# A change to a kernel

A Trainium2 kernel in Tile. Each change is traced through the code before it is run; then its result is given, and at the end why.

## The inputs

From the reference program:

~~~python
kernel_name = 'mk_hybrid_d1_jaxref_r4_ed8cb4'
~~~

The reference program's inputs, by name, type and shape:

~~~text
L0_attn_a_u: float32 [2, 2048, 256]
L0_attn_a_W_in: float32 [1288, 256]
L0_attn_a_conv_w: float32 [768, 4]
L0_attn_a_conv_b: float32 [768]
L0_attn_a_dt_bias: float32 [8]
L0_attn_a_A_log: float32 [8]
L0_attn_a_D: float32 [8]
L0_attn_a_norm_w: float32 [512]
L0_attn_a_W_out: float32 [256, 512]
L0_attn_b_w_qkv: float32 [3072, 256]
L0_attn_b_w_out: float32 [256, 1024]
L0_attn_b_ln_w: float32 [256]
L0_attn_b_ln_b: float32 [256]
L0_ffn_Wr: float32 [8, 256]
L0_ffn_br: float32 [8]
L0_ffn_Wl1: float32 [8, 256, 1024]
L0_ffn_bl1: float32 [8, 1024]
L0_ffn_Wl2: float32 [8, 512, 256]
L0_ffn_bl2: float32 [8, 256]
L0_ffn_biases_N: float32 [8]
~~~

## The kernel

This version passes the check below. Parts that the changes do not touch are left out, as marked.

~~~python
from contextlib import ExitStack
import concourse.bass as bass
import concourse.tile as tile
from concourse import mybir
from concourse.masks import make_identity
from concourse._compat import with_exitstack
F32 = mybir.dt.float32
AF = mybir.ActivationFunctionType
ALU = mybir.AluOpType
AX = mybir.AxisListType
P = 128
DM = 256
KD = DM // P
NB, L = 2, 2048
GT = 4
TG = GT * P
NS = L // TG
EPS = 1e-5
DI = 512
NH, HD = 8, 64
DS = 128
NC = (DI + 2 * DS) // P
KC = 4
AH, AD = 16, 64
AW = AH * AD
NA = AW // P
NE, FH = 8, 512
NHT = FH // P
NT = NB * L
TT = 2 * P
NPT = 2 * NT // TT
NHF = NE - 1
NTT = NPT + NHF
I32 = mybir.dt.int32
# ... lines 35 to 59 left out
):
    nc = tc.nc
    const = ctx.enter_context(tc.tile_pool(name="const", bufs=1))
    xpool = ctx.enter_context(tc.tile_pool(name="x", bufs=1))
    rt1 = ctx.enter_context(tc.tile_pool(name="rt1", bufs=1))
    rt2 = ctx.enter_context(tc.tile_pool(name="rt2", bufs=2))
    fe = ctx.enter_context(tc.tile_pool(name="fe", bufs=2))
    ctx.enter_context(tc.manual_schedule(engines={mybir.EngineType.SP}))
    lnp = ctx.enter_context(tc.tile_pool(name="ln", bufs=2))
    ps = ctx.enter_context(tc.tile_pool(name="ps", bufs=2, space=bass.MemoryType.PSUM))
    def bank(tag, name):
        return ps.tile([P, 512], F32, tag=tag, name=name)
    order = [(b, s) for s in range(NS) for b in range(NB)]
    xg = {}
    def flat(ap):
        return ap.rearrange("b l d -> (b l) d")
    def x_rows(ap, b, s):
        r = b * L + s * TG
        return ap[r : r + TG, :].rearrange("(t p) d -> p t d", p=P)
    def o_rows(ap, b, s):
        r = order.index((b, s)) * TG
        return ap[r : r + TG, :].rearrange("(t p) d -> p t d", p=P)
    def load_x(b, s, rows, more=None):
        n = (s * NB + b) % (6 if more else 4)
        pool = xpool if n < 4 else more
        xg[b, s] = pool.tile([P, GT, DM], F32, tag=f"x{n}", name=f"x{b}{s}", bufs=1)
        nc.sync.dma_start(xg[b, s], rows)
    ident = const.tile([P, P], F32, name="ident")
    make_identity(nc, ident)
    ones = const.tile([P, P], F32, name="ones")
    nc.gpsimd.memset(ones, 1.0)
    tri = const.tile([P, P], F32, name="tri")
# ... lines 92 to 94 left out
    low = const.tile([P, P], F32, name="low")
# ... lines 96 to 98 left out
    mid = const.tile([P, P], F32, name="mid")
    nc.vector.tensor_scalar(mid, tri, tri[:, P // 2 - 1 : P // 2], None, ALU.subtract)
    before = const.tile([P, NE, NE], F32, name="before")
# ... lines 102 to 104 left out
        pattern=[[1, NE], [-1, NE]],
        compare_op=ALU.is_gt,
        fill=0.0,
        base=0,
        channel_multiplier=0,
    )
    mhalf = const.tile([P, GT], F32, name="mhalf")
    nc.gpsimd.memset(mhalf, -0.5)
    load_x(*order[0], x_rows(flat(u), *order[0]))
    ssm_w = tc.tile_pool(name="ssm_w", bufs=1)
    ssm_wp = ssm_w.__enter__()
    w_in_sb = ssm_wp.tile([P, KD, w_in.shape[1]], F32, name="w_in_sb")
    nc.sync.dma_start(w_in_sb, w_in.rearrange("(k p) e -> p k e", p=P))
    def load_const(name, shape, src):
        t = const.tile(shape, F32, name=name)
        nc.sync.dma_start(t, src)
        return t
# ... lines 122 to 129 left out
    w_out_sb = ssm_wp.tile([P, DI // P, DM], F32, name="w_out_sb")
# ... lines 131 to 136 left out
    def count(name, shape, pattern, base=0, mult=0):
        t = const.tile(shape, F32, name=name)
        nc.gpsimd.iota(t, pattern, base=base, channel_multiplier=mult, allow_small_or_imprecise_dtypes=True)
        return t
    region = count("region", [P, NE], [[NT, NE]], base=-1)
    token = const.tile([P, NT // P], I32, name="token")
    nc.gpsimd.iota(token, [[P, NT // P]], base=0, channel_multiplier=1)
    nth = count("nth", [P, NTT], [[1, NTT]])
    steps = count("steps", [P, NT // P], [[P, NT // P]])
    expert = count("expert", [P, NE], [[1, NE]])
    fulls = count("fulls", [P, NT // TT - 1], [[TT, NT // TT - 1]], base=TT - 1)
    nr = (NE * NT + TT) // P
    lane = fe.tile([P, nr], I32, tag="xT", name="lane")
    nc.gpsimd.iota(lane, [[1, nr]], base=0, channel_multiplier=nr)
    nc.vector.tensor_scalar(lane, lane, TT - 1, None, ALU.bitwise_and)
    empty = fe.tile([P, nr, 2], F32, tag="gT", name="empty", bufs=1)
    nc.gpsimd.memset(empty, 0.0)
    nc.vector.tensor_scalar(lane, lane, NT, None, ALU.bitwise_or)
    nc.vector.tensor_copy(empty[:, :, 0].bitcast(I32), lane)
    zero = fe.tile([P, 2, DM], F32, tag="y", name="zero")
    nc.gpsimd.memset(zero, 0.0)
    class Aside:
        def __init__(self):
            self.waiting = []
        def add(self, steps):
            self.waiting.append(steps)
        def step(self, n=1):
            while n and self.waiting:
                try:
                    next(self.waiting[0])
                    n -= 1
                except StopIteration:
                    self.waiting.pop(0)
        def rest(self):
            while self.waiting:
                self.step()
    aside = Aside()
    def layernorm(x, name):
        st = lnp.tile([P, GT, 6], F32, tag="st", name=f"st_{name}")
        mv = lnp.tile([P, GT, 2], F32, tag="mv", name=f"mv_{name}")
        for t in range(GT):
            nc.vector.bn_stats(st[:, t, :], x[:, t, :])
            nc.vector.bn_aggr(mv[:, t, :], st[:, t, :])
        yield
        rs = lnp.tile([P, GT], F32, tag="rs", name=f"rs_{name}")
        nc.vector.tensor_scalar(rs, mv[:, :, 1], EPS, None, ALU.add)
        nc.gpsimd.tensor_tensor(rs, rs, mhalf, ALU.pow)
        yield
        xn = lnp.tile([P, GT, DM], F32, tag="xn", name=f"xn_{name}")
        for t in range(GT):
            nc.vector.tensor_scalar(
                xn[:, t, :], x[:, t, :], mv[:, t, 0:1], rs[:, t : t + 1], ALU.subtract, ALU.mult
            )
        return xn
    def transpose_group(dst, xn, name, scale=None, bias=None):
        for k in range(KD):
            pt = bank("T", f"pt_{name}_{k}")
            for t in range(GT):
                nc.tensor.transpose(pt[:, t * P : (t + 1) * P], xn[:, t, k * P : (k + 1) * P], ident)
            if scale is None:
                nc.scalar.copy(dst[:, k, :], pt)
            else:
                nc.scalar.activation(
                    dst[:, k, :], pt, AF.Identity, bias=bias[:, k : k + 1], scale=scale[:, k : k + 1]
                )
    def apart(i, group, reason):
        tc.declare_no_dep(i.ins, group=group, reason=reason)
        tc.add_to_no_dep_group(group, i.ins)
    class Experts:
        def __init__(self, name, acc):
            self.name, self.acc = name, acc
            self.seq, self.ts, self.tabs, self.next = [], {}, {}, [0, 0, 0]
            self.table = tc.dram_tile([(NE * NT + TT), 2], F32, name=f"table_{name}")
            self.xnd = tc.dram_tile([NT + TT, DM], F32, name=f"xnd_{name}")
            nc.sync.dma_start(self.table.rearrange("(p r) c -> p r c", p=P), empty)
            for to in (self.xnd, acc):
                nc.sync.dma_start(to[NT:, :].rearrange("(h p) d -> p h d", p=P), zero)
            self.off = rt2.tile([P, NE], F32, tag=f"off{name}", name=f"off0_{name}")
            nc.gpsimd.tensor_copy(self.off, region)
            self.pay = const.tile([P, NT // P, 2, 2], F32, name=f"pay_{name}")
            nc.gpsimd.tensor_copy(
                self.pay[:, :, :, 0].bitcast(I32), token.unsqueeze(2).to_broadcast([P, NT // P, 2])
            )
            self.taken = rt2.tile([P, NE], F32, tag=f"taken{name}", name=f"taken_{name}")
            nc.gpsimd.memset(self.taken, 0.0)
        def prepare(self, b, s, tag):
            name = self.name
            nm = f"{name}{b}{s}"
            x = xg[b, s]
            nc.sync.dma_start(o_rows(self.acc, b, s), x)
            xn = yield from layernorm(x, nm)
            nc.sync.dma_start(o_rows(self.xnd, b, s), xn)
            yield
            xT = rt2.tile([P, KD, TG], F32, tag="rxT", name=f"rxT_{nm}", bufs=1)
            transpose_group(xT, xn, nm)
            pr = bank(tag, f"pr_{nm}")
            for t in range(GT):
                for k in range(KD):
# ... lines 235 to 243 left out
            sc = rt2.tile(gn, F32, tag="sc", name=f"sc_{nm}")
# ... lines 245 to 250 left out
            se = rt2.tile(gn, F32, tag="se", name=f"se_{nm}")
            nc.vector.tensor_tensor(se, sc, bias_sb.unsqueeze(1).to_broadcast(gn), ALU.add)
            gt = rt2.tile(gnn, F32, tag="gt", name=f"gt_{nm}")
            eq = rt2.tile(gnn, F32, tag="eq", name=f"eq_{nm}", bufs=1)
# ... lines 255 to 260 left out
            sel = rt2.tile(gn, F32, tag="sel", name=f"sel_{nm}")
# ... lines 262 to 269 left out
            offs = rt2.tile(gn, F32, tag="offs", name=f"offs_{nm}")
            nc.vector.tensor_copy(offs[:, 0, :], self.off)
            for t in range(GT):
                if t + 1 < GT:
                    to = offs[:, t + 1, :]
                else:
                    self.off = to = rt2.tile([P, NE], F32, tag=f"off{name}", name=f"off_{nm}")
                nc.vector.tensor_tensor(to, offs[:, t, :], pk[:, n + t * NE : n + (t + 1) * NE], ALU.add)
            slot = rt2.tile(gn, F32, tag="slot", name=f"slot_{nm}")
            nc.vector.tensor_tensor(slot, offs, pk[:, 0:n].rearrange("p (t n) -> p t n", t=GT), ALU.add)
            nc.vector.tensor_tensor(slot, slot, sel, ALU.mult)
            hi = rt2.tile([P, GT], F32, tag="hi", name=f"hi_{nm}")
            lo = rt2.tile([P, GT], F32, tag="lo", name=f"lo_{nm}")
            nc.vector.tensor_reduce(hi, slot, AX.X, ALU.max)
            nc.vector.tensor_reduce(lo, slot, AX.X, ALU.add)
            at = rt2.tile([P, GT, 2], I32, tag="at", name=f"at_{nm}")
            nc.vector.tensor_tensor(at[:, :, 0], lo, hi, ALU.subtract)
            nc.vector.tensor_copy(at[:, :, 1], hi)
            yield
            mx = rt2.tile([P, GT], F32, tag="mx", name=f"mx_{nm}")
# ... lines 290 to 292 left out
            w = rt2.tile(gn, F32, tag="w", name=f"w_{nm}")
# ... lines 294 to 300 left out
            nc.vector.tensor_tensor(slot, slot, w, ALU.mult)
            nc.vector.tensor_reduce(pay[:, :, 1, 1], slot, AX.X, ALU.add)
            nc.vector.tensor_tensor(w, w, slot, ALU.subtract)
            nc.vector.tensor_reduce(pay[:, :, 0, 1], w, AX.X, ALU.add)
            return pay, at, self.off
        def enter(self, pay, at, off):
            for t in range(GT):
                for c in range(2):
                    i = nc.gpsimd.indirect_dma_start(
                        out=self.table,
                        out_offset=bass.IndirectOffsetOnAxis(ap=at[:, t, c : c + 1], axis=0),
                        in_=pay[:, t, c, :],
                        in_offset=None,
                    )
                    apart(i, f"table_{self.name}", "slots differ")
                    tc.declare_no_dep(i.ins, group=f"rows_{self.name}", reason="slots of full tiles are taken")
                yield
        def plan_early(self, groups, last, off):
            m = last - len(self.seq)
            full = (2 * groups * TG - NE * (TT - 1) + TT - 1) // TT
            assert last <= full and 0 < m <= 16
            name = f"{self.name}e{last}"
            def small(tag, shape):
                return rt1.tile([P, *shape], F32, tag=f"{tag}e", name=f"{tag}_{name}")
            cnt = small("cnt", [NE])
            nc.vector.tensor_tensor(cnt, off, region, ALU.subtract)
            nf = NT // TT - 1
            over = small("over", [NE, nf])
            nc.vector.tensor_tensor(
                over,
                cnt.unsqueeze(2).to_broadcast([P, NE, nf]),
                fulls.unsqueeze(1).to_broadcast([P, NE, nf]),
                ALU.is_gt,
            )
            left = small("left", [NE])
            nc.vector.tensor_reduce(left, over, AX.X, ALU.add)
            nc.vector.tensor_tensor(left, left, self.taken, ALU.subtract)
            cm = small("cm", [NE, NE])
            nc.vector.tensor_tensor(cm, before, left.unsqueeze(1).to_broadcast([P, NE, NE]), ALU.mult)
            ahead = small("ahead", [NE])
            nc.vector.tensor_reduce(ahead, cm, AX.X, ALU.add)
            cum = small("cum", [NE])
            nc.vector.tensor_tensor(cum, ahead, left, ALU.add)
            tn = [P, m, NE]
            past = small("past", [16, NE])[:, :m, :]
            nc.vector.tensor_tensor(
                past,
                nth[:, :m].unsqueeze(2).to_broadcast(tn),
                cum.unsqueeze(1).to_broadcast(tn),
                ALU.is_ge,
            )
            e = small("e", [16])[:, :m]
            nc.vector.tensor_reduce(e, past, AX.X, ALU.add)
            nc.vector.tensor_tensor(
                past, e.unsqueeze(2).to_broadcast(tn), expert.unsqueeze(1).to_broadcast(tn), ALU.is_equal
            )
            move = small("move", [NE])
            nc.vector.tensor_tensor(move, self.taken, ahead, ALU.subtract)
            nc.vector.tensor_tensor(past, past, move.unsqueeze(1).to_broadcast(tn), ALU.mult)
            row = small("row", [16])[:, :m]
            nc.vector.tensor_reduce(row, past, AX.X, ALU.add)
            nc.vector.tensor_tensor(row, row, nth[:, :m], ALU.add)
            nc.vector.tensor_scalar(row, row, float(TT), None, ALU.mult)
            nc.vector.scalar_tensor_tensor(row, e, float(NT), row, ALU.mult, ALU.add)
            plan_i = rt2.tile([P, 2, 16], I32, tag="plane", name=f"plan_{name}")
            nc.vector.tensor_copy(plan_i[:, 0, :m], e)
            nc.vector.tensor_copy(plan_i[:, 1, :m], row)
            nc.vector.tensor_scalar(ahead, ahead, -1.0, float(m), ALU.mult, ALU.add)
            nc.vector.tensor_scalar(ahead, ahead, 0.0, None, ALU.max)
            nc.vector.tensor_tensor(ahead, ahead, left, ALU.min)
            taken = rt2.tile([P, NE], F32, tag=f"taken{self.name}", name=f"taken_{name}")
            nc.vector.tensor_tensor(taken, self.taken, ahead, ALU.add)
            self.taken = taken
            self.seq += [(f"{self.name}e{len(self.seq) + i}", 2, plan_i, i, groups * TG) for i in range(m)]
            self.fetch(self.next[1] + 2, 0)
        def plan(self):
            name = self.name
            NPT = 2 * NT // TT - len(self.seq)
            NTT = NPT + NHF
            cnt = rt1.tile([P, NE], F32, tag="cnt", name=f"cnt_{name}")
            nc.vector.tensor_tensor(cnt, self.off, region, ALU.subtract)
            nk = NT // P
            over = rt1.tile([P, NE, nk], F32, tag="over", name=f"over_{name}")
# ... lines 384 to 389 left out
            def small(tag, shape):
                return rt1.tile([P, *shape], F32, tag=tag, name=f"{tag}_{name}")
# ... lines 392 to 396 left out
            nc.vector.tensor_tensor(left, two, self.taken, ALU.subtract)
            def sums(tag, of):
                cm = small(f"cm{tag}", [NE, NE])
                nc.vector.tensor_tensor(cm, before, of.unsqueeze(1).to_broadcast([P, NE, NE]), ALU.mult)
                cum = small(f"cum{tag}", [NE])
                nc.vector.tensor_reduce(cum, cm, AX.X, ALU.add)
                nc.vector.tensor_tensor(cum, cum, of, ALU.add)
                return cum
# ... lines 405 to 435 left out
            tn = [P, NTT, NE]
            def place(tag, at, cum, of):
                past = small("past", [NTT, NE])
                nc.vector.tensor_tensor(
                    past, at.unsqueeze(2).to_broadcast(tn), cum.unsqueeze(1).to_broadcast(tn), ALU.is_ge
                )
                e = small(f"e{tag}", [NTT])
                nc.vector.tensor_reduce(e, past, AX.X, ALU.add)
                nc.vector.tensor_tensor(past, past, of.unsqueeze(1).to_broadcast(tn), ALU.mult)
                n = small(f"n{tag}", [NTT])
                nc.vector.tensor_reduce(n, past, AX.X, ALU.add)
                return e, n, past
# ... lines 448 to 471 left out
            plan_i = rt1.tile([P, 2, NTT], I32, tag="plan", name=f"plan_{name}")
# ... lines 473 to 481 left out
        def tile(self, i, shape, tag, dtype=F32, bufs=2):
            nm, _, _, _, early = self.seq[i]
            pool = fe if early or i % 2 else self.f2
            return pool.tile(shape, dtype, tag=tag, name=f"{tag}_{nm}", bufs=bufs)
        def rows(self, i):
            nm, nh, plan_i, j, _ = self.seq[i]
            r = nc.sync.value_load(plan_i[0:1, 1, j : j + 1], min_val=0, max_val=NE * NT)
            tab = fe.tile([P, 2, 2], F32, tag="tab", name=f"tab_{nm}", bufs=28)
            i_ = nc.sync.dma_start(
                tab[:, :nh, :], self.table[bass.ds(r, nh * P), :].rearrange("(h p) c -> p h c", p=P)
            )
            if self.seq[i][4]:
                tc.add_to_no_dep_group(f"rows_{self.name}", i_.ins)
            self.tabs[i] = tab
        def load(self, i):
# ... lines 497 to 499 left out
            w1 = self.tile(i, [P, KD, 2 * FH], "w1")
            nc.sync.dma_start(w1, wl1[one].rearrange("n (k p) f -> p (n k) f", p=P))
            w2 = self.tile(i, [P, NHT, DM], "w2")
            nc.sync.dma_start(w2, wl2[one].rearrange("n (k p) d -> p (n k) d", p=P))
            b1 = fe.tile([P, 2 * NHT], F32, tag="b1", name=f"b1_{nm}", bufs=4)
            nc.sync.dma_start(b1, bl1[:, one, :].rearrange("p n j -> p (n j)"))
            b2 = self.tile(i, [P, DM], "b2")
# ... lines 507 to 509 left out
            xs = self.tile(i, [P, 2, DM], "xs")
            self.ts[i] = dict(nm=nm, nh=nh, tab=tab, w1=w1, w2=w2, b1=b1, b2=b2, ids=ids, xs=xs)
        def gather(self, i, h):
            t = self.ts.get(i)
            if t is not None and h < t["nh"]:
                nc.gpsimd.indirect_dma_start(
                    out=t["xs"][:, h, :],
                    out_offset=None,
                    in_=self.xnd[: self.seq[i][4] or NT + TT, :],
                    in_offset=bass.IndirectOffsetOnAxis(ap=t["ids"][:, h, 0:1], axis=0),
                )
        def fetch(self, tables, tiles, gather=True):
            while self.next[0] < min(tables, len(self.seq)):
                self.rows(self.next[0])
                self.next[0] += 1
            while self.next[1] < min(tiles, len(self.seq)):
                self.load(self.next[1])
                self.next[1] += 1
                if gather:
                    for h in range(2):
                        self.gather(self.next[1] - 1, h)
        def turn(self, i):
            t = self.ts[i]
            nm, nh = t["nm"], t["nh"]
            n = nh * P
            pt = bank("B" if self.seq[i][4] else "T", f"pxs_{nm}")
            for k in range(KD):
                for h in range(nh):
                    nc.tensor.transpose(
                        pt[:, k * n + h * P : k * n + (h + 1) * P], t["xs"][:, h, k * P : (k + 1) * P], ident
                    )
            xT = fe.tile([P, KD * TT], F32, tag="xT", name=f"xT_{nm}")
            nc.scalar.copy(xT[:, : KD * n], pt[:, : KD * n])
            t["xT"] = xT[:, : KD * n].rearrange("p (k t) -> p k t", k=KD)
        def up_part(self, t, i, tag):
            nm = t["nm"]
            n = t["nh"] * P
            p = bank(tag, f"pab_{nm}_{i}")
            for q, c in ((0, i), (1, NHT + i)):
                for k in range(KD):
                    nc.tensor.matmul(
                        p[:, q * n : (q + 1) * n],
                        t["w1"][:, k, c * P : (c + 1) * P],
                        t["xT"][:, k, :],
                        start=(k == 0),
                        stop=(k == KD - 1),
                    )
            sa = fe.tile([P, TT], F32, tag="sa", name=f"sa_{nm}_{i}", bufs=3)
            nc.scalar.activation(sa[:, :n], p[:, 0:n], AF.Silu, bias=t["b1"][:, i : i + 1])
            nc.vector.scalar_tensor_tensor(
                t["gT"][:, i, :n], p[:, n : 2 * n], t["b1"][:, NHT + i : NHT + i + 1], sa[:, :n], ALU.add, ALU.mult
            )
        def up(self, i):
            t = self.ts[i]
            nm = t["nm"]
            pool = fe if i % 2 else self.f2
            t["gT"] = pool.tile([P, NHT, TT], F32, tag="gT", name=f"gT_{nm}", bufs=1)
            if t["nh"] == 2:
                for j in range(NHT):
                    self.up_part(t, j, "AB"[j % 2])
                return
            for q in range(2):
                p = bank("AB"[q], f"pab_{nm}_{q}")
                for k in range(KD):
                    nc.tensor.matmul(
                        p,
                        t["xT"][:, k, :],
                        t["w1"][:, k, q * FH : (q + 1) * FH],
                        start=(k == 0),
                        stop=(k == KD - 1),
                    )
                u = self.f2.tile([P, FH], F32, tag=f"u{q}", name=f"u{q}_{nm}", bufs=1)
                if q:
                    nc.vector.tensor_copy(u, p)
                else:
                    nc.scalar.copy(u, p)
                t["u", q] = u
        def fold(self, i):
            t = self.ts[i]
            nm = t["nm"]
            if t["nh"] == 2:
                return
            ps2 = []
            for q in range(2):
                p = bank("AB"[q], f"put_{nm}_{q}")
                for j in range(NHT):
                    nc.tensor.transpose(p[:, j * P : (j + 1) * P], t["u", q][:, j * P : (j + 1) * P], ident)
                ps2.append(p)
            sa = self.f2.tile([P, FH], F32, tag="sh", name=f"sh_{nm}", bufs=1)
            for j in range(NHT):
                c = slice(j * P, (j + 1) * P)
                nc.scalar.activation(sa[:, c], ps2[0][:, c], AF.Silu, bias=t["b1"][:, j : j + 1])
                nc.vector.scalar_tensor_tensor(
                    t["gT"][:, j, :P], ps2[1][:, c], t["b1"][:, NHT + j : NHT + j + 1], sa[:, c], ALU.add, ALU.mult
                )
        def down(self, i, tag, then):
            t = self.ts.pop(i)
            nm, nh = t["nm"], t["nh"]
            po = bank(tag, f"pf_{nm}")
            for h in range(nh):
                for j in range(NHT):
                    nc.tensor.matmul(
                        po[:, h * DM : (h + 1) * DM],
                        t["gT"][:, j, h * P : (h + 1) * P],
                        t["w2"][:, j, :],
                        start=(j == 0),
                        stop=(j == NHT - 1),
                    )
            y = self.tile(i, [P, 2, DM], "y")
            by = fe.tile([P, 2, DM], F32, tag="by", name=f"by_{nm}", bufs=1)
            for h in range(nh):
                g = t["tab"][:, h, 1:2]
                nc.scalar.mul(by[:, h, :], t["b2"], g)
                nc.vector.scalar_tensor_tensor(
                    y[:, h, :], po[:, h * DM : (h + 1) * DM], g, by[:, h, :], ALU.mult, ALU.add
                )
            for h in range(nh):
                n = self.seq[then][1] if then in self.ts else 0
                if n == 2 or n and h:
                    self.gather(then, h if n == 2 else 0)
                elif h:
                    nc.gpsimd.memset(fe.tile([P, 1], F32, tag="sep", name=f"sep_{nm}"), 0.0)
                j = nc.gpsimd.indirect_dma_start(
                    out=self.acc[: self.seq[i][4] or NT + TT, :],
                    out_offset=bass.IndirectOffsetOnAxis(ap=t["ids"][:, h, 0:1], axis=0),
                    in_=y[:, h, :],
                    in_offset=None,
                    compute_op=ALU.add,
                )
                apart(j, f"add_{nm}", "tokens differ")
            if nh == 1 and then in self.ts:
                self.gather(then, self.seq[then][1] - 1)
        def early(self, ready):
            i = 0
            while True:
# ... lines 645 to 655 left out
                t["gT"] = fe.tile([P, NHT, TT], F32, tag="gT", name=f"gT_{t['nm']}", bufs=1)
# ... lines 657 to 663 left out
        def run(self):
            ahead = 3
            first = next(i for i, t in enumerate(self.seq) if not t[4])
            n = len(self.seq)
            with (
                tc.tile_pool(name=f"f2{self.name}", bufs=2) as self.f2,
                tc.manual_schedule(
                    engines={mybir.EngineType.Pool, mybir.EngineType.Activation, mybir.EngineType.DVE}
                ),
            ):
                self.fetch(first + ahead + 1, first + ahead)
                self.turn(first)
                for i in range(first, n):
                    self.fetch(i + ahead + 2, i + ahead + 1, gather=False)
                    self.up(i)
                    if i + 1 < n:
                        self.turn(i + 1)
                    if i > first:
                        self.down(i - 1, "C", i + ahead)
                    else:
                        for h in range(2):
                            self.gather(i + ahead, h)
                    self.fold(i)
                    if i == first + 2:
                        yield
                self.down(n - 1, "C", None)
    ffn = Experts("f", tc.dram_tile([NT + TT, DM], F32, name="resid"))
    last = Experts("g", tc.dram_tile([NT + TT, DM], F32, name="final"))
    with tc.tile_pool(name="ssm1", bufs=1) as s1, tc.tile_pool(name="ssm2", bufs=2) as s2:
        aneg = s1.tile([P, NH], F32, name="aneg")
# ... lines 694 to 701 left out
        for b in range(NB):
            tails[b] = s1.tile([P, NC, KC - 1], F32, tag=f"tail{b}", name=f"tail{b}")
            nc.gpsimd.memset(tails[b], 0.0)
            state[b] = s1.tile([P, DI], F32, tag=f"h{b}", name=f"h{b}")
            nc.gpsimd.memset(state[b], 0.0)
        ZX = DI + NC * P
        def project(b, s):
# ... lines 709 to 711 left out
            xT = s2.tile([P, KD, TG], F32, tag="xT", name=f"xT_{nm}")
# ... lines 713 to 724 left out
            v = s2.tile([P, GT, NH], F32, tag="v", name=f"v_{nm}")
# ... lines 726 to 731 left out
            e = s2.tile([P, GT, NH], F32, tag="e", name=f"e_{nm}")
            nc.vector.scalar_tensor_tensor(e, v, -1.0, v, ALU.mult, ALU.max)
            nc.scalar.activation(e, e, AF.Exp, scale=-1.0)
            r = s2.tile([P, GT, NH], F32, tag="r", name=f"r_{nm}")
# ... lines 736 to 738 left out
            q = s2.tile([P, GT, NH], F32, tag="q", name=f"q_{nm}")
            nc.vector.tensor_tensor(q, r, r, ALU.mult)
            g = s2.tile([P, GT, NH], F32, tag="g", name=f"g_{nm}")
# ... lines 742 to 745 left out
            dt = s2.tile([P, GT, NH], F32, tag="dt", name=f"dt_{nm}")
            nc.vector.tensor_scalar(dt, v, 0.0, None, ALU.max)
            nc.vector.scalar_tensor_tensor(dt, g, 2.0, dt, ALU.mult, ALU.add)
            da = s2.tile([P, GT, NH], F32, tag="da", name=f"da_{nm}")
# ... lines 750 to 759 left out
            row = s2.tile([n, P], F32, tag="row", name=f"row_{nm}")
            nc.scalar.copy(row, pe[0:n, P : 2 * P])
            nc.sync.dma_start(sums[b, s], row)
            cum = s2.tile([P, GT, NH], F32, tag="cum", name=f"cum_{nm}")
            nc.scalar.copy(cum.rearrange("p t h -> p (t h)"), pe[:, 3 * n : 4 * n])
            dec = s2.tile([P, 3, GT, NH], F32, tag="dec", name=f"dec_{nm}")
            nc.scalar.activation(dec.rearrange("p j t h -> p (j t h)"), pe[:, 0 : 3 * n], AF.Exp)
            yield
            pre = s1.tile([P, NC, KC - 1 + TG], F32, tag="pre", name=f"pre_{nm}")
            xc = s2.tile([P, NC, TG], F32, tag="xc", name=f"xc_{nm}")
# ... lines 770 to 801 left out
        def spread(b, s, t):
            lb = s2.tile([P, NH, P], F32, tag="lb", name=f"lb_{b}{s}{t}")
            nc.sync.dma_start(
                lb.rearrange("p h i -> p (h i)"),
                sums[b, s][t * NH : (t + 1) * NH, :].rearrange("h i -> (h i)").partition_broadcast(P),
            )
            return lb
        def chunk_front(b, s, t, g, lb):
# ... lines 810 to 815 left out
            sz = s2.tile([P, DI], F32, tag="sz", name=f"sz_{nm}")
            nc.scalar.activation(sz, pz, AF.Silu)
            lt = s2.tile([P, NH, P], F32, tag="lt", name=f"lt_{nm}", bufs=3)
# ... lines 819 to 827 left out
            dtx = s2.tile([P, DI], F32, tag="dtx", name=f"dtx_{nm}")
            dtxh = dtx.rearrange("p (h d) -> p h d", h=NH)
            nc.vector.tensor_tensor(dtxh, pxh, g["dt"][:, t, :].unsqueeze(2).to_broadcast(per_head), ALU.mult)
            xd = s2.tile([P, DI], F32, tag="xd", name=f"xd_{nm}")
# ... lines 832 to 837 left out
            bt = s2.tile([P, P], F32, tag="bt", name=f"bt_{nm}")
            nc.scalar.copy(bt, pb[:, 0:P])
            gm = s2.tile([P, P], F32, tag="gm", name=f"gm_{nm}")
            nc.vector.tensor_tensor(gm, pb[:, P : 2 * P], tri, ALU.mult)
            wx = s2.tile([P, DI], F32, tag="wx", name=f"wx_{nm}")
# ... lines 843 to 850 left out
        def chunk_back(b, s, t, g, f):
# ... lines 852 to 857 left out
            y = s2.tile([P, DI], F32, tag="y", name=f"y_{nm}", bufs=3)
# ... lines 859 to 882 left out
        def chunk_out(b, s, t, y):
            nm = f"{b}{s}{t}"
            yt = s2.tile([P, DI], F32, tag="yt", name=f"yt_{nm}")
            ss = s2.tile([P, 1], F32, tag="ss", name=f"ss_{nm}")
# ... lines 887 to 910 left out
        done, routed, between = None, 0, iter(())
        EARLY = {3: 5, 4: 9, 5: 13, 6: 17, 7: 21}
        tiles, late = Aside(), Aside()
        tiles.add(ffn.early(None))
        def routing(b, s):
            nonlocal routed
            routed_group = yield from ffn.prepare(b, s, "B")
            routed += 1
            late.add(entering(routed, routed_group))
            if routed + 3 < len(order):
                load_x(*order[routed + 3], x_rows(flat(u), *order[routed + 3]))
        def entering(n, group):
            if n < len(order):
                for _ in range(3 if n < 4 else 7):
                    yield
            yield from ffn.enter(*group)
            if n in EARLY:
                ffn.plan_early(n, EARLY[n], group[2])
        for i, (b, s, t) in enumerate(chunks):
# ... lines 930 to 934 left out
            if t == GT - 1:
                while aside.waiting and j < len(order) and order[j] not in groups:
                    aside.step()
            tiles.step()
# ... lines 939 to 962 left out
    attw = ctx.enter_context(tc.tile_pool(name="attw", bufs=1))
    w_qkv_sb = attw.tile([P, KD, 3, AW], F32, name="w_qkv_sb")
    w_o_sb = attw.tile([P, NA, DM], F32, name="w_o_sb")
# ... lines 966 to 969 left out
    nc.sync.dma_start(w_qkv_sb.rearrange("p k j e -> p k (j e)"), w_qkv.rearrange("(k p) e -> p k e", p=P))
    nc.sync.dma_start(w_o_sb, w_o.rearrange("(k p) d -> p k d", p=P))
    for _ in late:
        pass
    with tc.tile_pool(name="att1", bufs=1) as a1, tc.tile_pool(name="att2", bufs=2) as a2:
        SCALE = DM ** -0.5
        wvT = a1.tile([P, NA, TG], F32, tag="o0", name="wvT")[:, :, :DM]
        for c in range(0, NA, 2):
            pt = bank("T", f"pwv_{c}")
            for i in range(2):
                for k in range(KD):
# ... lines 981 to 984 left out
                    )
            nc.scalar.copy(wvT[:, c : c + 2, :], pt.rearrange("p (c d) -> p c d", c=2))
        w_ov = a1.tile([P, KD, DM], F32, name="w_ov")
        pw = bank("T", "pwov")
        for k in range(KD):
            for c in range(NA):
                nc.tensor.matmul(
                    pw[:, k * DM : (k + 1) * DM],
                    wvT[:, c, k * P : (k + 1) * P],
                    w_o_sb[:, c, :],
# ... lines 995 to 999 left out
        EARLY = {4: 5, 6: 9}
        def entered(experts, b, s):
            group = yield from experts.prepare(b, s, "T")
            yield from experts.enter(*group)
            n = order.index((b, s)) + 1
            if n in EARLY:
                experts.plan_early(n, EARLY[n], group[2])
                tiles.step()
        def front(s):
# ... lines 1009 to 1011 left out
            for i in range(2):
                x = xg[i, s]
                st = lnp.tile([P, GT, 6], F32, tag="st", name=f"st_l{i}{s}")
                mv = lnp.tile([P, GT, 2], F32, tag="mv", name=f"mv_l{i}{s}")
# ... lines 1016 to 1018 left out
                rs = lnp.tile([P, 2, GT], F32, tag="rs2", name=f"rs_l{i}{s}")
# ... lines 1020 to 1025 left out
            for i in range(2):
                x, mv, rs = xg[i, s], mvs[i], rss[i]
                xn = lnp.tile([P, GT, DM], F32, tag="xn", name=f"xn_m{i}{s}")
# ... lines 1029 to 1033 left out
                t = a2.tile([P, KD, TG], F32, tag=f"xT{i}", name=f"axT_{i}{s}")
# ... lines 1035 to 1039 left out
            xd = a2.tile([P, KD, TG], F32, tag="xdT", name=f"axd_{s}")
# ... lines 1041 to 1054 left out
        def scores(s, ts):
            xT, xd = inputs[s]
            if s not in sums:
                sums[s] = a2.tile([P, GT, 2, AH], F32, tag="sums", name=f"sums_{s}")
            def proj(tag, j, src, t, half, nm):
                p = bank(tag, nm)
                for k in range(KD):
                    nc.tensor.matmul(
                        p,
                        src[:, k, t * P : (t + 1) * P],
                        w_qkv_sb[:, k, j, half * TG : (half + 1) * TG],
                        start=(k == 0),
                        stop=(k == KD - 1),
                    )
                return p
            nh = TG // AD
            for t in ts:
                for half in range(AW // TG):
                    nm = f"{s}{t}{half}"
                    pk = proj("A", 1, xd, t, half, f"pk_{nm}")
                    kd = a2.tile([P, TG], F32, tag="kd", name=f"kd_{nm}")
                    nc.scalar.mul(kd, pk, SCALE)
                    qk = a2.tile([P, 2, TG], F32, tag="qk", name=f"qk_{nm}")
# ... lines 1078 to 1087 left out
        def weights(s):
# ... lines 1089 to 1096 left out
            row = a2.tile([n, TG], F32, tag="row", name=f"prow_{s}")
            nc.vector.tensor_copy(row, pt[0:n, :])
            nc.sync.dma_start(prob[s], row)
            o = [a1.tile([P, NA, TG], F32, tag=f"o{i}", name=f"o{i}_{s}") for i in range(2)]
            for c in range(0, NA, NA // 2):
                for i in range(2):
                    for h in range(2):
# ... lines 1104 to 1169 left out
        for s in range(NS):
# ... lines 1171 to 1181 left out
            if s + 1 < NS:
                scores(s + 1, range(GT // 2, GT))
                weights(s + 1)
        aside.rest()
        last.plan()
        tiles.rest()
    for _ in last.run():
        pass
    for k, (b, s) in enumerate(order):
        q = nc.sync if k % 2 else nc.scalar
        q.dma_start(
            out[b, s * TG : (s + 1) * TG, :].rearrange("(p r) d -> p (r d)", p=P),
            last.acc[k * TG : (k + 1) * TG, :].rearrange("(p r) d -> p (r d)", p=P),
        )
_OUT = ((NB, L, DM), "float32")
def _laid_out(i):
    import numpy as np
    def a(x):
        return np.ascontiguousarray(np.asarray(x))
    def g(name):
        return np.asarray(i[name])
    def columns(v):
        return a(v.reshape(-1, P).T)
    m, b, f = "L0_attn_a_", "L0_attn_b_", "L0_ffn_"
    return {
        "u": a(g(m + "u")),
        "w_in": a(g(m + "W_in").T),
        "conv_w": a(g(m + "conv_w").reshape(NC, P, KC).transpose(1, 0, 2)),
        "conv_b": columns(g(m + "conv_b")),
        "dt_bias": a(g(m + "dt_bias")),
        "a_log": a(g(m + "A_log")),
        "d_skip": a(g(m + "D")),
        "norm_w": columns(g(m + "norm_w")),
        "w_out": a(g(m + "W_out").T),
        "w_qkv": a(g(b + "w_qkv").reshape(AH, 3, AD, DM).transpose(3, 1, 0, 2).reshape(DM, 3 * AW)),
        "w_o": a(g(b + "w_out").T),
        "ln_w": columns(g(b + "ln_w")),
        "ln_b": columns(g(b + "ln_b")),
        "w_r": a(g(f + "Wr").T),
        "b_r": a(g(f + "br")),
        "wl1": a(g(f + "Wl1")),
        "bl1": a(g(f + "bl1").reshape(NE, 2 * NHT, P).transpose(2, 0, 1)),
        "wl2": a(g(f + "Wl2")),
        "bl2": a(g(f + "bl2")),
        "biases": a(g(f + "biases_N")),
    }
def kernel(**inputs):
# ... lines 1229 to 1235 left out
    for name, v in _laid_out(inputs).items():
        arrays[f"in_{name}_dram"] = v
        args.append(nc.dram_tensor(f"in_{name}_dram", v.shape, _mybir.dt.from_np(v.dtype), kind="ExternalInput").ap())
    shape, dtype = _OUT
    args.append(nc.dram_tensor("out_0_dram", shape, _mybir.dt.from_np(_np.dtype(dtype)), kind="ExternalOutput").ap())
# ... lines 1241 to 1245 left out
~~~

## The check

Each version is built for the chip and then run in the instruction-level simulator with its race detector on. The run must end, and the outputs must be finite and agree with the reference within bounds. A version can fail by a data race, a semaphore race, a deadlock, NaN or inf, wrong values, a read of memory that it has not written, or a refusal by the build. The simulator fills memory that was never written with NaN and refuses most reads of bytes that still belong to an earlier tile. Tile gives a tile its slot at its first write; tiles of one tag take their slots in the order in which the code first writes them, while other ready work may be reordered; a deadlock over slots is found when the kernel is built.

## Change 1, to the kernel above

~~~diff
--- before.py
+++ after.py
@@ -139,8 +139,14 @@
         nc.gpsimd.iota(t, pattern, base=base, channel_multiplier=mult, allow_small_or_imprecise_dtypes=True)
         return t
     region = count("region", [P, NE], [[NT, NE]], base=-1)
-    token = const.tile([P, NT // P], I32, name="token")
-    nc.gpsimd.iota(token, [[P, NT // P]], base=0, channel_multiplier=1)
+    def ids(name, shape, pattern, base=0):
+        t = const.tile(shape, I32, name=name)
+        nc.gpsimd.iota(t, pattern, base=base, channel_multiplier=1)
+        return t
+    token = ids("token", [P, NT // P], [[P, NT // P]])
+    place = ids("place", [P, NS, NB, GT], [[TG, NS], [L, NB], [P, GT]])
+    early_t = count("early_t", [P, TT // P], [[P, TT // P]], base=-TT, mult=1)
+    spare = count("spare", [P, TT // P, NE], [[NE * P, TT // P], [P, NE]], base=NE * NT + TT, mult=1)
     nth = count("nth", [P, NTT], [[1, NTT]])
     steps = count("steps", [P, NT // P], [[P, NT // P]])
     expert = count("expert", [P, NE], [[1, NE]])
@@ -149,8 +155,9 @@
     lane = fe.tile([P, nr], I32, tag="xT", name="lane")
     nc.gpsimd.iota(lane, [[1, nr]], base=0, channel_multiplier=nr)
     nc.vector.tensor_scalar(lane, lane, TT - 1, None, ALU.bitwise_and)
-    empty = fe.tile([P, nr, 2], F32, tag="gT", name="empty", bufs=1)
+    empty = fe.tile([P, nr, 3], F32, tag="gT", name="empty", bufs=1)
     nc.gpsimd.memset(empty, 0.0)
+    nc.vector.tensor_copy(empty[:, :, 2].bitcast(I32), lane)
     nc.vector.tensor_scalar(lane, lane, NT, None, ALU.bitwise_or)
     nc.vector.tensor_copy(empty[:, :, 0].bitcast(I32), lane)
     zero = fe.tile([P, 2, DM], F32, tag="y", name="zero")
@@ -203,27 +210,38 @@
         tc.declare_no_dep(i.ins, group=group, reason=reason)
         tc.add_to_no_dep_group(group, i.ins)
     class Experts:
-        def __init__(self, name, acc):
-            self.name, self.acc = name, acc
+        def __init__(self, name, acc, direct=False):
+            self.name, self.acc, self.direct = name, acc, direct
             self.seq, self.ts, self.tabs, self.next = [], {}, {}, [0, 0, 0]
-            self.table = tc.dram_tile([(NE * NT + TT), 2], F32, name=f"table_{name}")
+            n = NE * NT + TT
+            self.table = tc.dram_tile([n + (NE * TT if direct else 0), 3], F32, name=f"table_{name}")
             self.xnd = tc.dram_tile([NT + TT, DM], F32, name=f"xnd_{name}")
-            nc.sync.dma_start(self.table.rearrange("(p r) c -> p r c", p=P), empty)
-            for to in (self.xnd, acc):
+            nc.sync.dma_start(self.table[:n, :].rearrange("(p r) c -> p r c", p=P), empty)
+            for to in (self.xnd,) if direct else (self.xnd, acc):
                 nc.sync.dma_start(to[NT:, :].rearrange("(h p) d -> p h d", p=P), zero)
             self.off = rt2.tile([P, NE], F32, tag=f"off{name}", name=f"off0_{name}")
             nc.gpsimd.tensor_copy(self.off, region)
-            self.pay = const.tile([P, NT // P, 2, 2], F32, name=f"pay_{name}")
-            nc.gpsimd.tensor_copy(
-                self.pay[:, :, :, 0].bitcast(I32), token.unsqueeze(2).to_broadcast([P, NT // P, 2])
-            )
+            self.pay = const.tile([P, NT // P, 2, 3], F32, name=f"pay_{name}")
+            for c, of in ((0, token), (2, place.rearrange("p s b t -> p (s b t)"))):
+                nc.gpsimd.tensor_copy(
+                    self.pay[:, :, :, c].bitcast(I32), of.unsqueeze(2).to_broadcast([P, NT // P, 2])
+                )
+            self.rest, self.freed = None, []
+            if direct:
+                self.rest = const.tile([P, TT // P, 3], F32, name=f"rest_{name}")
+                nc.gpsimd.memset(self.rest, 0.0)
+                for c, base in ((0, NT), (2, 0)):
+                    nc.gpsimd.iota(
+                        self.rest[:, :, c].bitcast(I32), [[P, TT // P]], base=base, channel_multiplier=1
+                    )
             self.taken = rt2.tile([P, NE], F32, tag=f"taken{name}", name=f"taken_{name}")
             nc.gpsimd.memset(self.taken, 0.0)
         def prepare(self, b, s, tag):
             name = self.name
             nm = f"{name}{b}{s}"
             x = xg[b, s]
-            nc.sync.dma_start(o_rows(self.acc, b, s), x)
+            to = x_rows(self.acc, b, s) if self.direct else o_rows(self.acc, b, s)
+            nc.sync.dma_start(to, x)
             xn = yield from layernorm(x, nm)
             nc.sync.dma_start(o_rows(self.xnd, b, s), xn)
             yield
@@ -277,6 +295,15 @@
                 nc.vector.tensor_tensor(to, offs[:, t, :], pk[:, n + t * NE : n + (t + 1) * NE], ALU.add)
             slot = rt2.tile(gn, F32, tag="slot", name=f"slot_{nm}")
             nc.vector.tensor_tensor(slot, offs, pk[:, 0:n].rearrange("p (t n) -> p t n", t=GT), ALU.add)
+            if self.rest is not None and (b, s) == order[0]:
+                k = TT // P
+                kn = [P, k, NE]
+                free = rt1.tile(kn, F32, name="free_at")
+                nc.vector.tensor_tensor(free, slot[:, :k, :], early_t.unsqueeze(2).to_broadcast(kn), ALU.subtract)
+                nc.vector.tensor_tensor(free, free, spare, ALU.subtract)
+                nc.vector.scalar_tensor_tensor(free, sel[:, :k, :], 1.0, free, ALU.subtract, ALU.mult)
+                self.free = rt1.tile(kn, I32, name="free")
+                nc.vector.tensor_tensor(self.free, spare, free, ALU.subtract)
             nc.vector.tensor_tensor(slot, slot, sel, ALU.mult)
             hi = rt2.tile([P, GT], F32, tag="hi", name=f"hi_{nm}")
             lo = rt2.tile([P, GT], F32, tag="lo", name=f"lo_{nm}")
@@ -304,6 +331,20 @@
             nc.vector.tensor_reduce(pay[:, :, 0, 1], w, AX.X, ALU.add)
             return pay, at, self.off
         def enter(self, pay, at, off):
+            if self.rest is not None:
+                rest, self.rest = self.rest, None
+                for t in range(TT // P):
+                    for e in range(NE):
+                        i = nc.gpsimd.indirect_dma_start(
+                            out=self.table,
+                            out_offset=bass.IndirectOffsetOnAxis(ap=self.free[:, t, e : e + 1], axis=0),
+                            in_=rest[:, t, :],
+                            in_offset=None,
+                        )
+                        apart(i, f"free_{self.name}", "slots differ")
+                        self.freed.append(i.ins)
+                        if e % 2:
+                            yield
             for t in range(GT):
                 for c in range(2):
                     i = nc.gpsimd.indirect_dma_start(
@@ -313,6 +354,13 @@
                         in_offset=None,
                     )
                     apart(i, f"table_{self.name}", "slots differ")
+                    for j in self.freed:
+                        tc.add_manual_dep(
+                            i.ins,
+                            j.name,
+                            mybir.DependencyInfo(mybir.DependencyClass.Sync, mybir.DependencyReason.DATA),
+                            reason="behind the tokens that fill the first slots",
+                        )
                     tc.declare_no_dep(i.ins, group=f"rows_{self.name}", reason="slots of full tiles are taken")
                 yield
         def plan_early(self, groups, last, off):
@@ -486,7 +534,7 @@
         def rows(self, i):
             nm, nh, plan_i, j, _ = self.seq[i]
             r = nc.sync.value_load(plan_i[0:1, 1, j : j + 1], min_val=0, max_val=NE * NT)
-            tab = fe.tile([P, 2, 2], F32, tag="tab", name=f"tab_{nm}", bufs=28)
+            tab = fe.tile([P, 2, 3], F32, tag="tab", name=f"tab_{nm}", bufs=28)
             i_ = nc.sync.dma_start(
                 tab[:, :nh, :], self.table[bass.ds(r, nh * P), :].rearrange("(h p) c -> p h c", p=P)
             )
@@ -559,7 +607,7 @@
             nc.vector.scalar_tensor_tensor(
                 t["gT"][:, i, :n], p[:, n : 2 * n], t["b1"][:, NHT + i : NHT + i + 1], sa[:, :n], ALU.add, ALU.mult
             )
-        def up(self, i):
+        def up(self, i, between=None):
             t = self.ts[i]
             nm = t["nm"]
             pool = fe if i % 2 else self.f2
@@ -567,6 +615,8 @@
             if t["nh"] == 2:
                 for j in range(NHT):
                     self.up_part(t, j, "AB"[j % 2])
+                    if between is not None and j == 1:
+                        between()
                 return
             for q in range(2):
                 p = bank("AB"[q], f"pab_{nm}_{q}")
@@ -605,11 +655,13 @@
         def down(self, i, tag, then):
             t = self.ts.pop(i)
             nm, nh = t["nm"], t["nh"]
-            po = bank(tag, f"pf_{nm}")
+            pos = [bank(tag, f"pf_{nm}")] * 2
+            if i == len(self.seq) - 1:
+                pos[1] = bank(tag, f"pf1_{nm}")
             for h in range(nh):
                 for j in range(NHT):
                     nc.tensor.matmul(
-                        po[:, h * DM : (h + 1) * DM],
+                        pos[h][:, h * DM : (h + 1) * DM],
                         t["gT"][:, j, h * P : (h + 1) * P],
                         t["w2"][:, j, :],
                         start=(j == 0),
@@ -621,8 +673,9 @@
                 g = t["tab"][:, h, 1:2]
                 nc.scalar.mul(by[:, h, :], t["b2"], g)
                 nc.vector.scalar_tensor_tensor(
-                    y[:, h, :], po[:, h * DM : (h + 1) * DM], g, by[:, h, :], ALU.mult, ALU.add
+                    y[:, h, :], pos[h][:, h * DM : (h + 1) * DM], g, by[:, h, :], ALU.mult, ALU.add
                 )
+            c = 2 if self.direct else 0
             for h in range(nh):
                 n = self.seq[then][1] if then in self.ts else 0
                 if n == 2 or n and h:
@@ -630,8 +683,8 @@
                 elif h:
                     nc.gpsimd.memset(fe.tile([P, 1], F32, tag="sep", name=f"sep_{nm}"), 0.0)
                 j = nc.gpsimd.indirect_dma_start(
-                    out=self.acc[: self.seq[i][4] or NT + TT, :],
-                    out_offset=bass.IndirectOffsetOnAxis(ap=t["ids"][:, h, 0:1], axis=0),
+                    out=self.acc if self.direct else self.acc[: self.seq[i][4] or NT + TT, :],
+                    out_offset=bass.IndirectOffsetOnAxis(ap=t["ids"][:, h, c : c + 1], axis=0),
                     in_=y[:, h, :],
                     in_offset=None,
                     compute_op=ALU.add,
@@ -673,11 +726,11 @@
             ):
                 self.fetch(first + ahead + 1, first + ahead)
                 self.turn(first)
-                for i in range(first, n):
+                assert self.seq[-1][1] == 2
+                for i in range(first, n - 1):
                     self.fetch(i + ahead + 2, i + ahead + 1, gather=False)
                     self.up(i)
-                    if i + 1 < n:
-                        self.turn(i + 1)
+                    self.turn(i + 1)
                     if i > first:
                         self.down(i - 1, "C", i + ahead)
                     else:
@@ -686,9 +739,10 @@
                     self.fold(i)
                     if i == first + 2:
                         yield
+                self.up(n - 1, lambda: self.down(n - 2, "C", None))
                 self.down(n - 1, "C", None)
     ffn = Experts("f", tc.dram_tile([NT + TT, DM], F32, name="resid"))
-    last = Experts("g", tc.dram_tile([NT + TT, DM], F32, name="final"))
+    last = Experts("g", flat(out), direct=True)
     with tc.tile_pool(name="ssm1", bufs=1) as s1, tc.tile_pool(name="ssm2", bufs=2) as s2:
         aneg = s1.tile([P, NH], F32, name="aneg")
         nc.scalar.activation(aneg, alog, AF.Exp)
@@ -973,7 +1027,7 @@
         pass
     with tc.tile_pool(name="att1", bufs=1) as a1, tc.tile_pool(name="att2", bufs=2) as a2:
         SCALE = DM ** -0.5
-        wvT = a1.tile([P, NA, TG], F32, tag="o0", name="wvT")[:, :, :DM]
+        wvT = fe.tile([P, NA, DM], F32, tag="w1", name="wvT")
         for c in range(0, NA, 2):
             pt = bank("T", f"pwv_{c}")
             for i in range(2):
@@ -984,7 +1038,7 @@
                         ident,
                     )
             nc.scalar.copy(wvT[:, c : c + 2, :], pt.rearrange("p (c d) -> p c d", c=2))
-        w_ov = a1.tile([P, KD, DM], F32, name="w_ov")
+        w_ov = attw.tile([P, KD, DM], F32, name="w_ov")
         pw = bank("T", "pwov")
         for k in range(KD):
             for c in range(NA):
@@ -1094,7 +1148,7 @@
                 nc.tensor.transpose(
                     pt[0:n, t * P : (t + 1) * P], p[:, t].rearrange("p i h -> p (i h)"), ident
                 )
-            row = a2.tile([n, TG], F32, tag="row", name=f"prow_{s}")
+            row = a2.tile([n, TG], F32, tag="row", name=f"prow_{s}", bufs=1)
             nc.vector.tensor_copy(row, pt[0:n, :])
             nc.sync.dma_start(prob[s], row)
             o = [a1.tile([P, NA, TG], F32, tag=f"o{i}", name=f"o{i}_{s}") for i in range(2)]
@@ -1187,12 +1241,6 @@
         tiles.rest()
     for _ in last.run():
         pass
-    for k, (b, s) in enumerate(order):
-        q = nc.sync if k % 2 else nc.scalar
-        q.dma_start(
-            out[b, s * TG : (s + 1) * TG, :].rearrange("(p r) d -> p (r d)", p=P),
-            last.acc[k * TG : (k + 1) * TG, :].rearrange("(p r) d -> p (r d)", p=P),
-        )
 _OUT = ((NB, L, DM), "float32")
 def _laid_out(i):
     import numpy as np
~~~

### Trace

1. The diff, hunk by hunk.
 - `ids`, `place`, `early_t` and `spare` join `const`; `token` is rebuilt through `ids`.
 - `empty` goes to three columns (tag `gT` of `fe`); column 2 receives `lane`.
 - `Experts` gains `direct`, a longer three-column `table`, a three-column `pay`, `rest` and `freed`.
 - `prepare` writes x through `x_rows` when direct, and builds `free`.
 - `enter` issues 16 indirect writes first, with manual edges behind them.
 - `tab` becomes `[P, 2, 3]`, 28 buffers.
 - `up` takes a callback; `down` takes a second PSUM bank for the last tile and picks index column `c`.
 - `run` peels off its last trip and asserts `self.seq[-1][1] == 2`.
 - `last` accumulates into `flat(out)`; the final copy loop goes.
 - `wvT` moves to `fe` tag `w1`, `w_ov` to `attw`, `row` to one buffer.

2. Index of a token in `out`. `place` has pattern `[[TG, NS], [L, NB], [P, GT]]`, so its value is s*512 + b*2048 + t*128 + p. Flattened as (s b t), column k*GT+t matches the group order "for s ... for b". For group 0 it gives 0..511; for group 1 (b=1, s=0) 2048..2559; for group 7, 2048+1536+t*128+p, ending at 4095. `x_rows` starts at b*L + s*TG with "(t p)", the same rows. `out` has 4096 rows, so no index leaves it.

3. Size of `empty`: nr = 33024/128 = 258, times 3 times 4 = 3096 bytes, below gT's 4*256*4 = 4096. Column 2 is copied from `lane` after the AND and before the OR changes it in place; that WAR is on a tile and is tracked. Columns 0 and 2 are filled by copies and column 1 by the memset. Every element is defined.

4. Can a padding entry hit the same row of `out` as a real token in one DMA? Such a repeat loses an addition under the Trainium skill's DMA page, even if the addend is zero. Padding in lane l adds zero to row l, 0..255. Rows 0..255 are the first 256 tokens of group 0. Each has rank below 256 in its expert, so it lies in that expert's first tile only. Later tiles hold rows of at least 256, and their padding lanes are distinct. What of a partly filled first tile?

5. `free` answers that. Before the multiplication by `sel`, `slot` = e*4096 - 1 + c(r), c being the inclusive count. `early_t` = r - 256. For an unselected token, `(sel - 1) * (slot - early_t - spare)` is the negative of the bracket, and `spare - free` gives slot - early_t = e*4096 + 255 - (r - c(r)). Token 0 unselected: slot 255. Token 1 also unselected: slot 254. If 64 of 256 are selected, the last unselected token goes to 255 - 191 = 64, directly above the selected ones in 0..63. Its payload is (NT + r, 0, r). Selected tokens write `spare`, from 33024 to 33024 + 2047, and the table has 33024 + 2048 rows. All targets are unique. So the first tile always names distinct rows, and remaining padding is a subset of unselected rows. All values fit exactly in fp32.

6. Order of these writes. A real token with rank 64 must overwrite slot 64 after the filler does. The 16 filler writes share the no-dependency group `free_g`; the token writes declare `table_g` and `rows_g`, not `free_g`. Overlap on the whole `table` therefore still counts, and `tc.add_manual_dep(i.ins, j.name, ... Sync ...)` adds an edge to each of the 16 by name, for every token write. The issuing queue alone would not order them; these completion edges do. The initial `empty` write is outside both groups, so it precedes them by ordinary tracking.

7. New tiles `free_at` and `free` in `rt1` with one buffer: do they share a tag? `count` makes many `const` tiles from the one variable `t` with distinct names and no tag in a pool of one buffer, so the name is the tag. They do not share a slot. `free` is written in `prepare` of order[0] and read in the first `enter`. `rest` is initialised by a memset and two iotas. In float columns the bitcast form matches `pay`'s.

8. Column 2 at use: `t["ids"][:, h, c : c + 1]` with c = 2. The definition of `ids` in `load` is left out; `tab` has three columns and the row read fills all of them.

9. `out` as accumulator. `prepare` writes x to `out` on the SP queue; `down` later adds through the Pool queue, and successive tiles add to common rows. The earlier version did this on a `tc.dram_tile`; now the tensor is an external output. Is it tracked? The new code passes `out=self.acc` whole, so an add overlaps every x write and every earlier add. `apart` exempts only the two halves of one tile, whose rows differ by step 5. If accesses to an external tensor enter the history, the order is x write, then adds, each waiting for the last. The printed code shows no untracked declaration, but also no other external tensor that is both written and rewritten. This remains the riskiest access.

10. Early tiles of `last`: `EARLY = {4: 5, 6: 9}`. Tiles add while later groups still have x to write. Their rows belong to groups already prepared, and whole-tensor overlap makes later x writes wait on earlier adds. All edges follow program order, so no cycle arises.

11. `down`'s bank. For the last tile, `pos` holds two tiles of tag C, which has two buffers; four tags times two is eight banks. `pf` of tile n-2 is evacuated by DVE, so the second slot frees. h=0 uses columns 0:256 of one bank, h=1 columns 256:512 of the other, each with its own `start`. An early tile that is momentarily the end of `seq` may also take two, which only costs a slot.

12. The peeled trip. At i = n-2: up, turn(n-1), down(n-3), fold. Then `up(n-1, ...)` runs parts 0 and 1, down(n-2), parts 2 and 3, and finally down(n-1). Every fetch was capped by `len(self.seq)` already at n-2. gT(n-1) shares parity with n-3, which is already down; gT(n-2) is complete. `then` is None, which is not in `self.ts`, so no gather occurs. DVE and Activation order have all producers first. The assert depends on the end of `plan`, left out.

13. `wvT` takes 8*256*4 = 8192 bytes, exactly w1's 2*1024*4. "for _ in late: pass" stands before it; what `late` is there is left out, but a `run` paused at its `yield` fits, and then ffn's w1 users precede it. `last`'s loads come after it. `w_ov` grows `attw` by 2 KiB while `a1` loses 2 KiB; `row` saves 2 KiB in `a2`; the two `pay` tiles grow 256 bytes each. A total cannot be formed.

14. The eight extra yields in `enter` shift later routing. Whether an x slot is reloaded too early hangs on the attention loop, partly left out; `aside.rest()` drains before `last.plan()`.

15. The removed loop read `final` and wrote `out`. Every row of `out` is first written by a `prepare`, groups 0 to 7 covering 4096 rows.

16. Weighing: index arithmetic, duplicate avoidance and ordering of the table close. The riskiest access is the accumulation into `out`, closed by `out=self.acc` being given whole so that every pair overlaps; a data race there is the main alternative. A refusal through the assert or space is next. The forecast is a pass.

Verdict before the run: it passes the check (chance of passing: 68 in 100).

### Result

The version passed the check. It also gave the right result on a Trainium2 chip.

## Why change 1 passed

A near version failed with a data race:

~~~text
RaceCondition: Single-core race (core 0)
WRITE(table_g_175) without proper synchronization with prior op WRITE(table_g_175) that updates DMASW2_49 to 448, but this WRITE only waited on DMASW2_49 >= 432. Both are SDMA packets (numbered per (queue, engine) ring, over the whole run, in the order their producers registered them): prior is packet #218 on SWDGE queue 0 (qPoolDynamic) engine 15; current is packet #225 on SWDGE queue 0 (qPoolDynamic) engine 0: different SDMA engines of one queue, and nothing but a waited semaphore orders packets across engines. Remedy: wait the earlier DMA's semaphore before issuing the later one, or keep ev [cut]
[cut]
~~~

From that version to this one:

~~~diff
--- before.py
+++ after.py
@@ -227,5 +227,5 @@
                     self.pay[:, :, :, c].bitcast(I32), of.unsqueeze(2).to_broadcast([P, NT // P, 2])
                 )
-            self.rest = None
+            self.rest, self.freed = None, []
             if direct:
                 self.rest = const.tile([P, TT // P, 3], F32, name=f"rest_{name}")
@@ -343,4 +343,5 @@
                         )
                         apart(i, f"free_{self.name}", "slots differ")
+                        self.freed.append(i.ins)
                         if e % 2:
                             yield
@@ -354,4 +355,11 @@
                     )
                     apart(i, f"table_{self.name}", "slots differ")
+                    for j in self.freed:
+                        tc.add_manual_dep(
+                            i.ins,
+                            j.name,
+                            mybir.DependencyInfo(mybir.DependencyClass.Sync, mybir.DependencyReason.DATA),
+                            reason="behind the tokens that fill the first slots",
+                        )
                     tc.declare_no_dep(i.ins, group=f"rows_{self.name}", reason="slots of full tiles are taken")
                 yield
~~~

The table of `last` is where this could most easily have broken. `enter` first writes fillers at slots `self.free` picks, then tokens through `at`. Both can name one row: with 64 of the first 256 tokens selected by an expert, the last unselected one goes to slot 64, which the next selected token must overwrite. If the filler lands last, that token's index and weight are lost.

The line that keeps it right is `tc.add_manual_dep(`, which puts a Sync edge between every filler write kept in `self.freed` and each token write. The near version lacks only `self.freed` and these edges. Its run reports a WRITE to `table_g_175` that waited for `DMASW2_49 >= 432` where the earlier WRITE brings it to 448, one DMA's increment of 16 short. The pair is likely a filler and a token write. So the bookkeeping around the two `apart` groups had left out at least one needed wait; why is not printed.

The deciding rule stands in the message and in the Trainium skill's DMA page: one queue does not order two DMA writes whose packets ride different SDMA engines; a wait for the first one's full completion semaphore does. The kernel before the change had no fillers; its `table` writes went to differing slots, after the `empty` write.

The trace in hindsight. Step 6 decided it: it found the filler and token meeting in slot 64 and closed this with the manual edges. One sentence in it is false: "Overlap on the whole `table` therefore still counts". Without the edges the near version left a write to that table unordered, likely this pair, so the edges are what orders it. Step 16 then put the main risk in `out`, while the fault shown lay in `table`.

The result settles the doubts about tracking of `out`, the assert, space and the `x` slots. Step 5's inclusive count, step 8's `ids`, step 13's `late` and step 14's attention loop rested on left-out lines.

To carry over. When a change adds a second set of indirect DMA writes that may name rows a later set overwrites, and the sets sit in no-dependency groups, check for a completion edge from every earlier write to every later one rather than trusting overlap tracking or the shared queue.
